# A change to a kernel

A Trainium2 kernel in raw Bass. Each change is traced through the code before it is run; then its result is given, and at the end why.

## The inputs

From the reference program:

~~~python
kernel_name = 'mk_perceiver_d4_seqx_r8_1b890d'
~~~

The reference program's inputs, by name, type and shape:

~~~text
x: float32 [1, 64, 128]
ctx_768: float32 [1, 6272, 96]
mask_BxS_bf1: bool [1, 64]
mask_BxS2_bf1: bool [1, 6272]
L0_xattn_Wq: float32 [128, 128]
L0_xattn_bq: float32 [128]
L0_xattn_Wk: float32 [96, 128]
L0_xattn_bk: float32 [128]
L0_xattn_Wv: float32 [96, 128]
L0_xattn_bv: float32 [128]
L0_xattn_Wo: float32 [128, 128]
L0_xattn_bo: float32 [128]
L0_xattn_ln_gamma: float32 [128]
L0_xattn_ln_beta: float32 [128]
L0_attn_ln0_g: float32 [128]
L0_attn_ln0_b: float32 [128]
L0_attn_ln1_g: float32 [128]
L0_attn_ln1_b: float32 [128]
L0_attn_time_decay: float32 [128]
L0_attn_time_first: float32 [128]
L0_attn_tm_k: float32 [128]
L0_attn_tm_v: float32 [128]
L0_attn_tm_r: float32 [128]
L0_attn_Wk: float32 [128, 128]
L0_attn_Wv: float32 [128, 128]
L0_attn_Wr: float32 [128, 128]
L0_attn_Wo: float32 [128, 128]
L0_attn_cm_k: float32 [128]
L0_attn_cm_r: float32 [128]
L0_attn_Wck: float32 [128, 512]
L0_attn_Wcv: float32 [512, 128]
L0_attn_Wcr: float32 [128, 128]
L0_ffn_w_router: float32 [128, 8]
L0_ffn_w1: float32 [8, 128, 512]
L0_ffn_b1: float32 [8, 512]
L0_ffn_w2: float32 [8, 512, 128]
L0_ffn_b2: float32 [8, 128]
L1_xattn_Wq: float32 [128, 128]
L1_xattn_bq: float32 [128]
L1_xattn_Wk: float32 [128, 96]
L1_xattn_bk: float32 [128]
L1_xattn_Wv: float32 [128, 96]
L1_xattn_bv: float32 [128]
L1_xattn_Wo: float32 [128, 128]
L1_xattn_bo: float32 [128]
L1_attn_w_qkv: float32 [128, 192]
L1_attn_w_o: float32 [128, 128]
L1_ffn_clip_x: float32 [1]
L1_ffn_clip_down: float32 [1]
L1_ffn_w_gate: float32 [352, 128]
L1_ffn_w_up: float32 [352, 128]
L1_ffn_w_down: float32 [128, 352]
L2_xattn_Wq: float32 [128, 128]
L2_xattn_Wk: float32 [96, 128]
L2_xattn_Wv: float32 [96, 128]
L2_xattn_W_film_in: float32 [128, 256]
L2_xattn_b_film_in: float32 [256]
L2_xattn_W_film_out: float32 [128, 256]
L2_xattn_b_film_out: float32 [256]
L2_xattn_g_norm_in: float32 [128]
L2_xattn_b_norm_in: float32 [128]
L2_xattn_g_norm_out: float32 [128]
L2_xattn_b_norm_out: float32 [128]
L2_xattn_g_ffn: float32 [128]
L2_xattn_b_ffn: float32 [128]
L2_xattn_W1: float32 [128, 512]
L2_xattn_b1: float32 [512]
L2_xattn_W2: float32 [512, 128]
L2_xattn_b2: float32 [128]
L2_xattn_log_dt: float32 [128]
L2_xattn_A_re: float32 [128, 64]
L2_xattn_A_im: float32 [128, 64]
L2_xattn_C_re: float32 [128, 64]
L2_xattn_C_im: float32 [128, 64]
L2_xattn_D_skip: float32 [128]
L2_xattn_mod_gate: float32 []
L2_attn_w_q: float32 [128, 128]
L2_attn_b_q: float32 [128]
L2_attn_w_k: float32 [128, 128]
L2_attn_b_k: float32 [128]
L2_attn_w_v: float32 [128, 128]
L2_attn_b_v: float32 [128]
L2_attn_w_o: float32 [128, 128]
L2_attn_b_o: float32 [128]
L2_ffn_in_proj_w: float32 [384, 128]
L2_ffn_in_proj_b: float32 [384]
L2_ffn_out_proj_w: float32 [128, 128]
L2_ffn_out_proj_b: float32 [128]
L2_ffn_ln1_g: float32 [128]
L2_ffn_ln1_b: float32 [128]
L2_ffn_ln2_g: float32 [128]
L2_ffn_ln2_b: float32 [128]
L2_ffn_w_group: float32 [128, 4]
L2_ffn_b_group: float32 [4]
L2_ffn_w_expert: float32 [4, 128, 2]
L2_ffn_b_expert: float32 [4, 2]
L2_ffn_w1: float32 [8, 128, 256]
L2_ffn_b1: float32 [8, 256]
L2_ffn_w2: float32 [8, 256, 128]
L2_ffn_b2: float32 [8, 128]
L3_xattn_Wq: float32 [128, 128]
L3_xattn_bq: float32 [128]
L3_xattn_Wkv: float32 [256, 96]
L3_xattn_bkv: float32 [256]
L3_xattn_Wo: float32 [128, 128]
L3_xattn_bo: float32 [128]
L3_attn_w_dec_attn: float32 [128, 128]
L3_attn_w_out: float32 [128, 256]
L3_attn_b_out: float32 [128]
L3_ffn_Wfc_s: float32 [128, 512]
L3_ffn_bfc_s: float32 [512]
L3_ffn_Wproj_s: float32 [512, 128]
L3_ffn_bproj_s: float32 [128]
L3_ffn_Wr: float32 [128, 8]
L3_ffn_Wfc: float32 [8, 128, 512]
L3_ffn_bfc: float32 [8, 512]
L3_ffn_Wproj: float32 [8, 512, 128]
L3_ffn_bproj: float32 [8, 128]
~~~

## The kernel

This version passes the check below. Parts that the changes do not touch are left out, as marked.

~~~python
from contextlib import ExitStack
from itertools import count, islice
import concourse.bass as bass
from concourse import mybir
import numpy as np
F32 = mybir.dt.float32
BF16 = mybir.dt.bfloat16
F16 = mybir.dt.float16
I32 = mybir.dt.int32
U8 = mybir.dt.uint8
ACT = mybir.ActivationFunctionType
ALU = mybir.AluOpType
AX_X = mybir.AxisListType.X
T = 64
C = 128
H = 16
DH = C // H
G = 4
HG = H // G
KEYS = 6272
CTX = 96
KT_TILES = KEYS // 128
CHUNK = 512
CHUNKS = -(-KEYS // CHUNK)
SUPER = 896
SUPERS = KEYS // SUPER
TPS = SUPER // 128
HALF = SUPER // 2
E = 8
# ... lines 30 to 35 left out
LN_EPS = 1e-5
SCALE = DH ** -0.5
# ... lines 38 to 43 stand in the diff
EARLY1 = [4, 2, 4, 2, 0]
EARLY3 = [2, 1, 1, 0, 4, 0, 2, 2, 2]
MAX_SUPERS = [3, 2, 2]
BIAS_ROW = 4096.0
QUERY_GAIN = 2.0 ** 9
# ... lines 49 to 90 left out
SMALL = ["consts", "l0x", "l0a", "l0f", "l1x", "l1a", "l1f", "l2x", "l2a", "l2f", "l3x", "l3a", "l3f"]
def width(pack):
    return sum(cols for _, _, cols in PACKS[pack])
def column(pack, name):
    at = 0
    for n, rows, cols in PACKS[pack]:
# ... lines 97 to 102 left out
        self.sem, self.base, self.order, self.sent = sem, 0, [], 0
    def stage(self, *names):
        assert self.sent == len(self.order), self.order[self.sent:]
        self.base += len(self.order)
        self.order, self.sent = list(names), 0
    def mark(self, name):
        assert self.order[self.sent] == name, (self.order[self.sent], name)
        self.sent += 1
        return self.sem, 1
    def at(self, name):
        return self.sem, self.base + self.order.index(name) + 1
class Chain:
    def __init__(self, engine, sem):
        self.engine, self.sem, self.n = engine, sem, 0
    def __call__(self, ins):
        self.n += 1
        ins.then_inc(self.sem, 1)
        self.engine.wait_ge(self.sem, self.n)
def spread(ap, axis, shape):
    return ap.unsqueeze(axis).to_broadcast(shape)
class Memory:
    def __init__(self, nc, ctx, dram):
        self.nc, self.ctx, self.dram = nc, ctx, dram
        def sb(name, shape, dt=F32):
            return ctx.enter_context(nc.sbuf_tensor(name, shape, dt))
        self.sem = lambda name: ctx.enter_context(nc.semaphore(name))
        self.homes = {}
        self.psum = ctx.enter_context(nc.psum_tensor("psum", [128, 8, 512], F32))
        self.x = sb("x", [T, C])
        self.wide = sb("wide", [128, 2 * KEYS])
        self.ctx_t = sb("ctx_t", [CTX + 2, KEYS])
        self.ring = sb("ring", [128, KT_TILES * CTX])
        self.values = sb("values", [128, KT_TILES * TILE_VALUES + 32 - PAIR])
        self.value_pairs = self.values[:, 0:KT_TILES * TILE_VALUES].rearrange("p (n r) -> p n r", r=PAIR)
        self.experts = sb("experts", [128, width("experts3")])
        self.ctx_top = sb("ctx_top", [CTX + 1, SUPERS + 1])
        self.rows = sb("rows", [T, width("rows")])
        self.packs = {}
# ... lines 141 to 150 left out
        self.ones = sb("ones", [128, 128])
        self.kernel_reversed = sb("kernel_reversed", [C, T])
        self.xn = sb("xn", [T, C])
        self.stats = sb("stats", [T, 6])
# ... lines 155 to 161 stand in the diff
        self.pool_done = Events(self.sem("pool_done"))
        self.ones_row = self.sem("ones_row")
# ... lines 164 to 169 left out
    def w(self, pack, name):
        at, rows, cols = column(pack, name)
        return self.packs[pack][0:rows, at:at + cols]
    def row(self, name):
        at, _, cols = column("rows", name)
        return self.rows[:, at:at + cols]
# ... lines 176 to 179 left out
def dve_moments(mem, source, event, slot=0):
    nc, step = mem.nc, mem.dve_step
# ... lines 182 to 188 left out
def dve_normalised(mem, out, source, when):
    mem.nc.vector.wait_ge(*mem.pool_done.at(when))
    return mem.nc.vector.tensor_scalar(out, source, mem.moments[:, 0:1], mem.rstd[:, 1:2],
                                       ALU.subtract, ALU.mult)
def load_context(mem, sp):
# ... lines 194 to 201 stand in the diff
    pool.memset(mem.value_pairs[:, :, 2 * DH:PAIR], 1.0).then_inc(event, 1)
class EarlyValues:
    def __init__(self, mem, pack):
        self.mem, self.pack = mem, pack
        self.projected, self.copied = mem.sem(f"{pack}_early_projected"), mem.sem(f"{pack}_early_copied")
        self.units_projected = self.units_copied = 0
    def tiles(self, unit):
        first = unit // 2 * TPS + unit % 2 * 4
        tiles = range(first, first + (3 if unit % 2 else 4))
        return tiles, self.mem.psum[:, 5 + unit % 2, 0:len(tiles) * C]
    def pe(self, pe, count):
        for unit in range(self.units_projected, self.units_projected + count):
# ... lines 214 to 220 stand in the diff
                last = self.mem.nc.tensor.matmul(
                    bank[:, i * C:(i + 1) * C], self.mem.ctx_t[0:CTX + 1, t * 128:(t + 1) * 128],
# ... lines 223 to 225 left out
    def act(self, act, count):
        for unit in range(self.units_copied, self.units_copied + count):
            tiles, bank = self.tiles(unit)
            act.wait_ge(self.projected, unit + 1)
            self.mem.nc.scalar.activation(
                self.mem.value_pairs[:, tiles[0] * PAIRS:(tiles[-1] + 1) * PAIRS, 0:2 * DH],
                bank.rearrange("p (n r) -> p n r", r=2 * DH), ACT.Identity).then_inc(self.copied, 1)
        self.units_copied += count
def load_pack(mem, sp, pack):
    sp.dma_start(mem.packs[pack][:, :], mem.dram[pack]).then_inc(mem.loaded[pack], 16)
def load_later(mem, sp):
    for pack in ["l0a", "l0f"]:
        load_pack(mem, sp, pack)
    sp.dma_start(mem.experts[:, 0:width("experts0")], mem.dram["experts0"]).then_inc(mem.loaded["experts0"], 16)
    for pack in ["l1x", "l1a", "l1f", "l3f"]:
        load_pack(mem, sp, pack)
def stage_load(mem):
    nc, dram = mem.nc, mem.dram
    constants_set = mem.sem("constants_set")
    with nc.Block(no_gpsimd_drain=True) as block:
# ... lines 246 to 252 stand in the diff
                .then_inc(mem.loaded["rows_first"], 16)
            load_context(mem, sp)
        @block.vector
# ... lines 256 to 262 stand in the diff
    step = mem.dve_step
    pack = "l0x"
    ps = mem.psum
    ident = mem.w("consts", "ident")
    four_heads = mem.w("consts", "four_heads")
    NUMERATOR_BANK, DEN_BANK, Y_BANK, O_BANK = 1, 2, 0, 3
    RING, PROBS = 2, 4
    HALVES = 2 * SUPERS
# ... lines 271 to 291 stand in the diff
    parts_of_keys = mem.experts[:, 0:KEYS].bitcast(F16).rearrange("p (u n k) -> p u n k", u=SUPERS, n=2)
    probs = mem.ring[:, 0:PROBS * H * T].rearrange("p (b n) -> p b n", b=PROBS)
# ... lines 294 to 296 left out
    with ExitStack() as local:
        def sb(name, shape, dt=F32):
            return local.enter_context(nc.sbuf_tensor(f"{pack}_{name}", shape, dt))
        keys_abs = sb("keys_abs", [CTX + 1, C])
        key_gain, exp_gain = sb("key_gain", [C, 1]), sb("exp_gain", [C, 1])
        bound, power, inverse = sb("bound", [C, 1]), sb("power", [C, 1]), sb("inverse", [C, 1])
        zeros16 = sb("zeros16", [1, 4 * T], BF16)
        xnT = sb("xnT", [C, T])
        QT = sb("QT", [C, T])
        Qbd = sb("Qbd", [C, HG, T])
        Q_high, Q_low = sb("Q_high", [C, HG * T], F16), sb("Q_low", [C, HG * T], F16)
        Q_stack = sb("Q_stack", [C, G, HG * T], F16)
        OT = sb("OT", [C, 2, T])
        weighed, rden = sb("weighed", [C, 2, 2, T]), sb("rden", [C, 2, T])
        residual = sb("residual", [T, C])
# ... lines 312 to 317 stand in the diff
            @block.sync
            def _(sp):
                sp.dma_start(mem.packs["consts"][:, CONSTS_FIRST:], mem.dram["consts"][:, CONSTS_FIRST:])\
                    .then_inc(mem.loaded["consts"], 16)
# ... lines 322 to 336 stand in the diff
            def _(pe):
                def keys(n):
                    if n >= 2:
                        pe.wait_ge(low_ready, n - 1)
                        pe.wait_ge(squares_ready, n - 1)
                    nc.tensor.matmul(ps[:, 1 + n % 2, 0:HALF], mem.w(pack, "Wk"),
                                     mem.ctx_t[0:CTX + 1, n * HALF:(n + 1) * HALF], start=True, stop=True)\
                        .then_inc(keys_projected, 1)
                def values(u):
                    if u >= 2:
                        pe.wait_ge(values_copied, u - 1)
                    for j in range(TPS):
                        key = u * SUPER + j * 128
                        last = nc.tensor.matmul(ps[:, 4 + 2 * (u % 2) + j // 4, (j % 4) * C:(j % 4 + 1) * C],
                                                mem.ctx_t[0:CTX + 1, key:key + 128], mem.w(pack, "Wv"),
                                                start=True, stop=True)
                    last.then_inc(values_projected, 1)
# ... lines 354 to 402 stand in the diff
                        last = nc.tensor.matmul(ps[:, 4 + pair + g // 2, (g % 2) * 256:(g % 2 + 1) * 256],
                                                stack[0:STACK, u, g, j * 128:(j + 1) * 128],
                                                Q_stack[0:STACK, g, :], start=True, stop=True)
                    last.then_inc(scores_ready, 1)
                def weigh(t):
                    pe.wait_ge(probs_ready, t + 1)
                    for pair in range(PAIRS):
                        quarter, half, at = pair % 4, pair // 4, t * TILE_VALUES + pair * PAIR
                        last = nc.tensor.matmul(
                            ps[32 * quarter:32 * quarter + 32, O_BANK, 128 * half:128 * half + 128],
                            mem.values[:, at:at + 32], probs[:, t % PROBS, 2 * T * pair:2 * T * (pair + 1)],
                            start=False, stop=t == KT_TILES - 1 and half == 1)
                    last.then_inc(pv_done, 1)
# ... lines 416 to 425 stand in the diff
                for t in range(0, KT_TILES, 2):
                    pair = range(t, min(t + 2, KT_TILES))
# ... lines 428 to 434 stand in the diff
                pe.wait_ge(*dve_done.at("weighed"))
                for a in range(2):
                    nc.tensor.matmul(ps[:, DEN_BANK, 0:2 * T], own_sum[:, a, :], weighed[:, a, :, :],
                                     start=a == 0, stop=a == 1)
                for a in range(2):
# ... lines 440 to 445 stand in the diff
                                            stop=b == 1)
                last.then_inc(*pe_done.mark("projected"))
            @block.scalar
            def _(act):
                def square(n):
                    u, half = n // 2, slice((n % 2) * HALF, (n % 2 + 1) * HALF)
# ... lines 452 to 456 left out
                def high(n):
                    u, half = n // 2, slice((n % 2) * HALF, (n % 2 + 1) * HALF)
                    nc.scalar.activation(parts_of_keys[:, u, 0, half], ps[:, 1 + n % 2, 0:HALF], ACT.Identity,
                                         scale=key_gain[:, :]).then_inc(high_ready, 1)
                def copy_values(u):
                    bank = 4 + 2 * (u % 2)
                    act.wait_ge(values_projected, u + 1)
                    nc.scalar.activation(mem.value_pairs[:, u * TPS * PAIRS:(u + 1) * TPS * PAIRS, 0:2 * DH],
# ... lines 465 to 483 stand in the diff
                        act.wait_ge(scales_ready, u + 1)
# ... lines 485 to 490 left out
                    if j in (3, 5) and u + AHEAD < SUPERS:
# ... lines 492 to 507 stand in the diff
            @block.vector
            def _(dve):
                v = nc.vector
                def high(n):
                    u, half = n // 2, slice((n % 2) * HALF, (n % 2 + 1) * HALF)
                    dve.wait_ge(squares_ready, n + 1)
                    v.tensor_scalar(parts_of_keys[:, u, 0, half], ps[:, 1 + n % 2, 0:HALF], key_gain[:, :], None,
                                    ALU.mult).then_inc(high_ready, 1)
                def low(n):
                    u, half = n // 2, slice((n % 2) * HALF, (n % 2 + 1) * HALF)
                    dve.wait_ge(high_ready, n + 1)
# ... lines 519 to 528 stand in the diff
                                    ALU.mult).then_inc(scales_ready, 1)
                def context_top(piece):
                    dve.wait_ge(mem.loaded[f"ctx{piece}"], 16)
                    for u in range(*CTX_PIECES[piece]):
                        ins = v.tensor_reduce(mem.ctx_top[:, u:u + 1], mem.ctx_t[0:CTX + 1, u * SUPER:(u + 1) * SUPER],
                                              AX_X, ALU.max, apply_absolute_value=True)
                    return ins
                dve.wait_ge(mem.loaded["x"], 16)
                dve_moments(mem, mem.x[:, :], "var")
                v.memset(zeros16[:, :], 0.0)
                dve.wait_ge(mem.loaded[pack], 16)
# ... lines 540 to 607 stand in the diff
                    .then_inc(*dve_done.mark("weighed"))
# ... lines 609 to 621 left out
def stage_long_attention(mem, level):
    nc = mem.nc
    pe_done, act_done, dve_done, pool_done = mem.pe_done, mem.act_done, mem.dve_done, mem.pool_done
    step = mem.dve_step
    pack = f"l{level}x"
    ps = mem.psum
    ident = mem.w("consts", "ident")
    four_heads = mem.w("consts", "four_heads")
# ... lines 630 to 632 left out
    HALVES = 2 * SUPERS
    STACK = 98
    BATCHES = [(0, 2), (2, 4), (4, 6), (6, 7)]
    PER_BATCH = 13
    N_CHUNKS = len(MAX_SUPERS)
# ... lines 638 to 640 left out
    first = [(n, s) for n in range(2 * MAX_SUPERS[0]) for s in range(2)]
# ... lines 642 to 659 left out
    def sem(name):
        return mem.sem(f"{pack}_{name}")
    keys_projected, high_ready, low_ready = sem("keys_projected"), sem("high_ready"), sem("low_ready")
    stacked = [sem(f"stacked{b}") for b in range(len(BATCHES))]
# ... lines 664 to 671 left out
    def stacked_with(u):
        return stacked[next(b for b, (lo, hi) in enumerate(BATCHES) if lo <= u < hi)], 16 * PER_BATCH
# ... lines 674 to 677 left out
    stack = mem.wide[:, :].bitcast(F16).rearrange("p (u g k) -> p u g k", u=SUPERS, g=G)
    parts_of_keys = mem.experts[:, 0:KEYS].bitcast(F16).rearrange("p (u n k) -> p u n k", u=SUPERS, n=2)
# ... lines 680 to 686 left out
    with ExitStack() as local:
        def sb(name, shape, dt=F32):
            return local.enter_context(nc.sbuf_tensor(f"{pack}_{name}", shape, dt))
        key_gain, query_gain = sb("key_gain", [C, 1]), sb("query_gain", [C, 1])
        exp_gain, gain = sb("exp_gain", [C, 1]), sb("gain", [C, 1])
        power, inverse = sb("power", [C, 1]), sb("inverse", [C, 1])
        q_top, q_top1 = sb("q_top", [C, 1]), sb("q_top1", [1, 1])
        spare = mem.experts[:, KEYS:KEYS + 12 * T]
        keys_abs = spare[0:CTX + 1, 10 * T:12 * T]
        xnT, QT = spare[:, 0:T], spare[:, T:2 * T]
        Qbd = spare[:, 2 * T:6 * T].rearrange("p (h t) -> p h t", t=T)
        Q_high, Q_low = spare[:, 6 * T:8 * T].bitcast(F16), spare[:, 8 * T:10 * T].bitcast(F16)
        Q_stack = sb("Q_stack", [STACK, N_CHUNKS, G, HG * T], F16)
# ... lines 700 to 709 left out
        weighed, rden = sb("weighed", [C, 2, 2, T]), sb("rden", [C, 2, T])
        residual = sb("residual", [T, C])
        with nc.Block(no_gpsimd_drain=True) as block:
            @block.sync
            def _(sp):
                for b, (lo, hi) in enumerate(BATCHES):
                    sp.wait_ge(high_ready, 2 * hi)
                    sp.wait_ge(low_ready, 2 * hi)
                    for g in range(G):
                        for block_row, part in enumerate([0, 1, 0]):
                            sp.dma_start(stack[32 * block_row:32 * block_row + 32, lo:hi, g, :],
                                         parts_of_keys[32 * g:32 * g + 32, lo:hi, part, :]).then_inc(stacked[b], 16)
# ... lines 722 to 769 left out
                nc.tensor.transpose(ps[0:C, 0, 0:T], mem.xn[:, :], ident[0:T, 0:T]).then_inc(*pe_done.mark("xnT"))
                project_more(1)
                pe.wait_ge(*dve_done.at("xnT"))
                nc.tensor.matmul(ps[0:C, 0, 256:320], mem.w(pack, "Wq"), xnT[:, :], start=True, stop=True)\
# ... lines 774 to 909 left out
            def _(pool):
                pool_rstd(mem, "var", "rstd")
# ... lines 912 to 953 left out
                v.tensor_copy(xnT[:, :], ps[0:C, 0, 0:T]).then_inc(*dve_done.mark("xnT"))
# ... lines 955 to 1076 left out
                    v.tensor_copy(gathered, last_sums).then_inc(*dve_done.mark("weighed"))
# ... lines 1078 to 1085 left out
def stage_rwkv(mem):
    nc = mem.nc
    pe_done, act_done, dve_done, pool_done = mem.pe_done, mem.act_done, mem.dve_done, mem.pool_done
    step = mem.dve_step
    ps = mem.psum
    ident = mem.w("consts", "ident")
# ... lines 1092 to 1096 left out
    def w(name):
        return mem.w("l0a", name)
    with ExitStack() as local:
        def sb(name, shape, dt=F32):
            return local.enter_context(nc.sbuf_tensor("l0a_" + name, shape, dt))
# ... lines 1102 to 1170 left out
            def _(pool):
                pool_rstd(mem, "var", "rstd")
                pool_rstd(mem, "a_var", "a_rstd")
                pool_rstd(mem, "c_var", "c_rstd")
# ... lines 1175 to 1251 left out
        self.mem, self.name, self.n, self.chunks, self.function = mem, name, experts, hidden // C, function
# ... lines 1253 to 1265 left out
        lo, hi = b * self.per_bank, min(self.n, (b + 1) * self.per_bank)
# ... lines 1267 to 1279 left out
        mem, nc = self.mem, self.mem.nc
# ... lines 1281 to 1286 left out
        mem, nc, w = self.mem, self.mem.nc, self.chunks
# ... lines 1288 to 1311 left out
        mem, v = self.mem, self.mem.nc.vector
# ... lines 1313 to 1326 left out
        mem, v, ch = self.mem, self.mem.nc.vector, self.chunks
# ... lines 1328 to 1339 left out
        mem = self.mem
# ... lines 1341 to 1343 left out
    v, step = mem.nc.vector, mem.dve_step
# ... lines 1345 to 1352 left out
    v, step = mem.nc.vector, mem.dve_step
# ... lines 1354 to 1357 left out
def stage_topk_experts(mem, level):
    nc = mem.nc
    pe_done, act_done, dve_done, pool_done = mem.pe_done, mem.act_done, mem.dve_done, mem.pool_done
    step = mem.dve_step
    name = f"l{level}f"
    n_experts = E + (level == 3)
    ps = mem.psum
# ... lines 1365 to 1371 left out
    with ExitStack() as local:
        def sb(label, shape, dt=F32):
            return local.enter_context(nc.sbuf_tensor(f"{name}_{label}", shape, dt))
        experts = Experts(mem, sb, name, n_experts, HID, ACT.Gelu_apprx_tanh, (w1, w2))
        xnT = sb("xnT", [C, T])
        scores, top, total = sb("scores", [T, E]), sb("top", [T, 1]), sb("total", [T, 1])
        padded, work, best, mask = sb("padded", [T, 16]), sb("work", [T, 16]), sb("best", [T, 8]), sb("mask", [T, E])
# ... lines 1379 to 1393 left out
            def _(act):
                act.wait_ge(*dve_done.at("scores"))
                nc.scalar.activation(padded[:, 0:E], scores[:, :], ACT.Exp).then_inc(*act_done.mark("exp"))
                experts.act_hidden(act)
            @block.gpsimd
            def _(pool):
                pool_rstd(mem, "var", "rstd")
# ... lines 1401 to 1407 left out
                v.tensor_copy(xnT[:, :], ps[0:C, 0, 0:T]).then_inc(*dve_done.mark("xnT"))
# ... lines 1409 to 1431 left out
    DVE = ["Qbd", "less_max", "probs", "PT", "OT"]
    def __init__(self, mem, sb, mask):
        self.mem, self.mask = mem, mask
        self.QT, self.KT, self.V = sb("QT", [C, T]), sb("KT", [C, T]), sb("V", [T, C])
        at = iter(range(self.RING, mem.ring.shape[1], HG * T))
# ... lines 1437 to 1439 left out
        self.Qbd, self.weighted, self.S, self.P = ring(1), ring(1), ring(2), ring(2)
# ... lines 1441 to 1444 left out
        nc, mem, ps = self.mem.nc, self.mem, self.mem.psum
# ... lines 1446 to 1467 left out
        mem = self.mem
# ... lines 1469 to 1471 left out
        mem, shape = self.mem, [C, HG, T]
# ... lines 1473 to 1476 left out
        mem, v, step, ps = self.mem, self.mem.nc.vector, self.mem.dve_step, self.mem.psum
# ... lines 1478 to 1503 left out
    pe_done, act_done, dve_done, pool_done = mem.pe_done, mem.act_done, mem.dve_done, mem.pool_done
    step, ps = mem.dve_step, mem.psum
    ident = mem.w("consts", "ident")
# ... lines 1507 to 1515 left out
        xnT = sb("xnT", [C, T])
        qkv = sb("qkv", [T, (QK + G) * DH])
        squares, unit = sb("squares", [T, QK, DH]), sb("unit", [T, QK, DH])
        sums, norms, half = sb("sums", [T, QK]), sb("norms", [T, QK]), sb("half", [T, QK])
# ... lines 1520 to 1523 left out
            def _(sp):
                sp.wait_ge(mem.mask_row, 1)
                sp.dma_start(mem.ctx_t[CTX + 1:CTX + 2, :].rearrange("o (n k) -> o n k", n=KT_TILES), mem.mask_bias[:, :])\
                    .then_inc(mem.loaded["mask"], 16)
# ... lines 1528 to 1530 left out
                nc.tensor.transpose(ps[0:C, 0, 0:T], mem.xn[:, :], ident[0:T, 0:T]).then_inc(*pe_done.mark("xnT"))
# ... lines 1532 to 1544 left out
            def _(act):
                heads.act(act)
            @block.gpsimd
            def _(pool):
                pool_rstd(mem, "var", "rstd")
                pool_power(mem, norms[:, :], sums[:, :], half[:, :], dve_done.at("squares"), "norms")
# ... lines 1551 to 1560 left out
                v.tensor_copy(xnT[:, :], ps[0:C, 0, 0:T]).then_inc(*dve_done.mark("xnT"))
# ... lines 1562 to 1565 left out
                v.tensor_reduce(sums[:, :], squares[:, :, :], AX_X, ALU.add).then_inc(*dve_done.mark("squares"))
# ... lines 1567 to 1591 left out
    pe_done, act_done, dve_done, pool_done = mem.pe_done, mem.act_done, mem.dve_done, mem.pool_done
    step, ps = mem.dve_step, mem.psum
    ident = mem.w("consts", "ident")
# ... lines 1595 to 1655 left out
            def _(act):
                act.wait_ge(mem.loaded["l1f"], 16)
                at, _, _ = column("l1f", "clip_x")
                nc.scalar.activation(clips[:, :], mem.packs["l1f"][:, at:at + 2], ACT.Exp, scale=-1.0)\
                    .then_inc(*act_done.mark("clips"))
                act.wait_ge(*pe_done.at("gate_up"))
                nc.scalar.activation(silu[:, :], ps[0:T, 5, 0:FFQ], ACT.Silu).then_inc(*act_done.mark("silu"))
            @block.gpsimd
            def _(pool):
                pool_rstd(mem, "var", "rstd")
# ... lines 1666 to 1729 left out
    pe_done, act_done, dve_done, pool_done = mem.pe_done, mem.act_done, mem.dve_done, mem.pool_done
    step, ps = mem.dve_step, mem.psum
# ... lines 1732 to 1737 left out
    def w(name):
        return mem.w("l2a", name)
# ... lines 1740 to 1747 left out
            def _(sp):
                sp.dma_start(mem.experts[:, 0:width("experts2")], mem.dram["experts2"])\
                    .then_inc(mem.loaded["experts2"], 16)
# ... lines 1751 to 1766 left out
            def _(act):
                heads.act(act)
                early.act(act, sum(EARLY3[0:4]))
            @block.gpsimd
            def _(pool):
                pool_rstd(mem, "var", "rstd")
                pool_value_ones(mem, mem.value_ones)
                pool.wait_ge(mem.value_ones, 2)
# ... lines 1775 to 1806 left out
    def w(name):
        return mem.w("l2f", name)
# ... lines 1809 to 1852 left out
            def _(act):
                heads.act(act)
                early.act(act, sum(EARLY3[4:8]))
                act.wait_ge(*dve_done.at("scores"))
                nc.scalar.activation(exps[:, :], scores[:, :], ACT.Exp).then_inc(*act_done.mark("gate_exps"))
                early.act(act, EARLY3[8])
                experts.act_hidden(act)
            @block.gpsimd
            def _(pool):
                pool_rstd(mem, "var", "rstd")
                pool_rstd(mem, "mid_var", "mid_rstd")
                pool_rstd(mem, "out_var", "out_rstd")
# ... lines 1865 to 1967 left out
            def _(act):
                act.wait_ge(*dve_done.at("less_max"))
                nc.scalar.activation(P[:, :], S[:, :], ACT.Exp, accum_out=total[:, :])\
                    .then_inc(*act_done.mark("exps"))
                act.wait_ge(*dve_done.at("out"))
                nc.scalar.activation(out[:, :], out[:, :], ACT.Tanh).then_inc(*act_done.mark("tanh"))
            @block.gpsimd
            def _(pool):
                pool_rstd(mem, "var", "rstd")
# ... lines 1977 to 2033 left out
        def w(name):
            return mem.w("l2x", name)
# ... lines 2036 to 2154 left out
    def w(name):
        return mem.w("l2x", name)
# ... lines 2157 to 2187 left out
            def _(sp):
                for name in ["l2a", "l2f", "l3a"]:
                    load_pack(mem, sp, name)
                sp.dma_start(token8[:, :], mem.dram["token_mask"].to_broadcast([C, T])).then_inc(masks_loaded, 16)
                sp.dma_start(ctx_tiles, mem.dram["ctx_tiles"]).then_inc(tiles_loaded, 16)
                sp.wait_ge(tiles_loaded, 16)
# ... lines 2194 to 2293 left out
            def _(pool):
                pool_rstd(mem, "var", "rstd")
                pool_rstd(mem, "a_var", "a_rstd")
                state_kernel.pool(pool)
                pool_rstd(mem, "x_mid_var", "h_rstd")
                pool_rstd(mem, "out_var", "out_rstd")
# ... lines 2300 to 2411 left out
        def _(sp):
            sp.dma_start(mem.dram["out"], mem.x[:, :]).then_inc(stored, 16)
            sp.wait_ge(stored, 16)
            for pack in SMALL:
                sp.wait_ge(mem.loaded[pack], 16)
# ... lines 2417 to 2568 left out
~~~

## The check

Each version is built for the chip and then run in the instruction-level simulator with its race detector on. The run must end, and the outputs must be finite and agree with the reference within bounds. A version can fail by a data race, a semaphore race, a deadlock, NaN or inf, wrong values, a read of memory that it has not written, or a refusal by the build. The simulator fills memory that was never written with NaN and refuses most reads of bytes that still belong to an earlier tile.

## Change 1, to the kernel above

~~~diff
--- before.py
+++ after.py
@@ -38,6 +38,7 @@
 LOWEST = -3.0e38
 CTX_PIECES = [(0, 2), (2, 4), (4, 6), (6, 7)]
 CONSTS_FIRST = 128 + HG
+WARMING = 5
 PAIRS = H // 2
 PAIR = 2 * DH + 1
 TILE_VALUES = PAIRS * PAIR
@@ -155,7 +156,7 @@
         self.moments = sb("moments", [T, 2])
         self.rstd = sb("rstd", [T, 2])
         self.loaded = {p: self.sem("loaded_" + p) for p in
-                       SMALL + ["x", "consts_first", "rows_first", "ctx0", "ctx1", "ctx2", "ctx3", "mask", "rows", "experts0", "experts2", "experts3"]}
+                       SMALL + ["x", "consts_first", "rows_first", "l0x_rest", "ctx0", "ctx1", "ctx2", "ctx3", "mask", "rows", "experts0", "experts2", "experts3"]}
         self.pe_done = Events(self.sem("pe_done"))
         self.act_done = Events(self.sem("act_done"))
         self.dve_done = Events(self.sem("dve_done"))
@@ -194,8 +195,12 @@
     for n, (lo, hi) in enumerate(CTX_PIECES):
         piece = slice(lo * SUPER, hi * SUPER)
         sp.dma_start(mem.ctx_t[0:CTX, piece], mem.dram["ctx_t"][:, piece]).then_inc(mem.loaded[f"ctx{n}"], 16)
-def pool_ones_row(mem):
-    mem.nc.gpsimd.memset(mem.ctx_t[CTX:CTX + 1, :], 1.0).then_inc(mem.ones_row, 1)
+def ones_row(mem, engine, half):
+    engine.memset(mem.ctx_t[CTX:CTX + 1, half * KEYS // 2:(half + 1) * KEYS // 2], 1.0).then_inc(mem.ones_row, 1)
+def warm(mem, pe, count):
+    for _ in range(count):
+        mem.nc.tensor.matmul(mem.psum[:, 2, 0:512], mem.ones[:, :], spread(mem.ones[:, :], 1, [128, 4, 128]),
+                             start=True, stop=True)
 def pool_value_ones(mem, event):
     pool = mem.nc.gpsimd
     mem.pool_step(pool.memset(mem.values[:, KT_TILES * TILE_VALUES:], 0.0))
@@ -214,7 +219,7 @@
             tiles, bank = self.tiles(unit)
             if unit == 0:
                 pe.wait_ge(self.mem.loaded[self.pack], 16)
-                pe.wait_ge(self.mem.ones_row, 1)
+                pe.wait_ge(self.mem.ones_row, 2)
             if unit >= 2:
                 pe.wait_ge(self.copied, unit - 1)
             for i, t in enumerate(tiles):
@@ -246,7 +251,7 @@
         @block.sync
         def _(sp):
             sp.dma_start(mem.x[:, :], dram["x"]).then_inc(mem.loaded["x"], 16)
-            load_pack(mem, sp, "l0x")
+            sp.dma_start(mem.packs["l0x"][:, 0:3 * C], dram["l0x"][:, 0:3 * C]).then_inc(mem.loaded["l0x"], 16)
             sp.dma_start(mem.packs["consts"][:, 0:CONSTS_FIRST], dram["consts"][:, 0:CONSTS_FIRST])\
                 .then_inc(mem.loaded["consts_first"], 16)
             sp.dma_start(mem.rows[:, 0:C], dram["rows"][:, 0:C].to_broadcast([T, C]))\
@@ -256,7 +261,16 @@
         def _(dve):
             nc.vector.memset(mem.ones[:, :], 1.0).then_inc(constants_set, 1)
             nc.vector.memset(mem.minus_half[:, :], -0.5).then_inc(constants_set, 1)
+            ones_row(mem, nc.vector, 0)
             dve.wait_ge(constants_set, 2)
+            dve.wait_ge(mem.ones_row, 1)
+        @block.gpsimd
+        def _(pool):
+            ones_row(mem, nc.gpsimd, 1)
+        @block.tensor
+        def _(pe):
+            pe.wait_ge(constants_set, 1)
+            warm(mem, pe, WARMING)
 def stage_first_attention(mem):
     nc = mem.nc
     pe_done, act_done, dve_done, pool_done = mem.pe_done, mem.act_done, mem.dve_done, mem.pool_done
@@ -271,21 +285,27 @@
     STACK = 96
     PARTS = 12
     AHEAD = 3
-    act_done.stage()
+    BATCHES = [(0, 1), (1, 3), (3, 5), (5, 7)]
+    blocks = [(g, block_row) for g in range(G) for block_row in range(3)]
+    OF_SCALAR = [(g, 2) for g in range(G)]
+    OF_SYNC = [[block for block in blocks if b or block not in OF_SCALAR] for b in range(len(BATCHES))]
+    act_done.stage("Q_stack")
     pe_done.stage("xnT", "Qp", "QT", "key_bound", "own", "projected")
-    dve_done.stage("var", "xn", "xnT", "q_sum", "Qn", "QT", "bounds", "key_gain", "Q_stack", "weighed",
+    dve_done.stage("var", "xn", "xnT", "q_sum", "Qn", "QT", "Q_parts", "bounds", "key_gain", "weighed",
                    "OT", "out_var", "x")
     pool_done.stage("rstd", "q_rsqrt", "out_rstd")
     def sem(name):
         return mem.sem(f"{pack}_{name}")
     keys_projected, high_ready, low_ready = sem("keys_projected"), sem("high_ready"), sem("low_ready")
-    stacked = [sem(f"stacked{u}") for u in range(SUPERS)]
+    stacked = [sem(f"stacked{b}") for b in range(len(BATCHES))]
+    rows_ready, turned = sem("rows_ready"), sem("turned")
+    def stacked_with(u):
+        return stacked[next(b for b, (lo, hi) in enumerate(BATCHES) if lo <= u < hi)], 16 * PARTS
     values_projected, values_copied = sem("values_projected"), sem("values_copied")
     scores_ready, probs_ready = sem("scores_ready"), sem("probs_ready")
     pv_done = sem("pv_done")
     squares_ready, norms_ready = sem("squares_ready"), sem("norms_ready")
-    key_sums_ready, key_rsqrt_ready, scales_ready = (
-        sem("key_sums_ready"), sem("key_rsqrt_ready"), sem("scales_ready"))
+    key_rsqrt_ready, scales_ready = sem("key_rsqrt_ready"), sem("scales_ready")
     def tiles_of(u):
         return slice(u * TPS, (u + 1) * TPS)
     stack = mem.wide[:, :].bitcast(F16).rearrange("p (u g k) -> p u g k", u=SUPERS, g=G)
@@ -312,6 +332,7 @@
         Qp, Qn, sq = sb("Qp", [T, C]), sb("Qn", [T, C]), sb("sq", [T, C])
         q_sum, q_rsqrt = sb("q_sum", [T, 1]), sb("q_rsqrt", [T, 1])
         squares = mem.experts[:, KEYS:KEYS + 2 * SUPER].rearrange("p (n k) -> p n k", n=2)
+        norm_rows = mem.experts[0:64, KEYS + 2 * SUPER:KEYS + 2 * SUPER + 512]            .rearrange("q (p t) -> q p t", t=4)
         key_sums, key_scale = sb("key_sums", [128, KT_TILES]), sb("key_scale", [128, KT_TILES])
         z, zn = sb("z", [T, C]), sb("zn", [T, C])
         with nc.Block(no_gpsimd_drain=True) as block:
@@ -322,15 +343,34 @@
                 sp.dma_start(mem.rows[:, C:], mem.dram["rows"][:, C:].to_broadcast([T, width("rows") - C]))\
                     .then_inc(mem.loaded["rows"], 16)
                 sp.dma_start(mem.mask8[:, :], mem.dram["context_mask"]).then_inc(mem.loaded["mask"], 16)
-                for u in range(SUPERS):
-                    sp.wait_ge(high_ready, 2 * u + 2)
-                    sp.wait_ge(low_ready, 2 * u + 2)
-                    for g in range(G):
-                        for block_row, part in enumerate([0, 1, 0]):
-                            sp.dma_start(stack[32 * block_row:32 * block_row + 32, u, g, :],
-                                         parts_of_keys[32 * g:32 * g + 32, u, part, :]).then_inc(stacked[u], 16)
+                sp.dma_start(mem.packs["l0x"][:, 3 * C:], mem.dram["l0x"][:, 3 * C:])\
+                    .then_inc(mem.loaded["l0x_rest"], 16)
+                def turn_norms(u):
+                    sp.wait_ge(rows_ready, u + 1)
+                    for quarter, first, tiles in [(0, 0, 4), (1, 4, 3)]:
+                        sp.dma_start(key_sums[:, u * TPS + first:u * TPS + first + tiles],
+                                     norm_rows[32 * quarter:32 * quarter + 1, :, 0:tiles]).then_inc(turned, 16)
+                def stack_keys(b):
+                    lo, hi = BATCHES[b]
+                    sp.wait_ge(high_ready, 2 * hi)
+                    sp.wait_ge(low_ready, 2 * hi)
+                    for g, block_row in OF_SYNC[b]:
+                        sp.dma_start(stack[32 * block_row:32 * block_row + 32, lo:hi, g, :],
+                                     parts_of_keys[32 * g:32 * g + 32, lo:hi, block_row % 2, :]).then_inc(stacked[b], 16)
+                turn_norms(0)
+                stack_keys(0)
+                turn_norms(1)
+                stack_keys(1)
+                turn_norms(2)
+                turn_norms(3)
+                stack_keys(2)
+                turn_norms(4)
+                turn_norms(5)
+                stack_keys(3)
+                turn_norms(6)
                 for semaphore in stacked:
                     sp.wait_ge(semaphore, 16 * PARTS)
+                sp.wait_ge(turned, 32 * SUPERS)
                 sp.wait_ge(norms_ready, SUPERS)
                 load_later(mem, sp)
             @block.tensor
@@ -354,49 +394,51 @@
                 def norms(u):
                     pe.wait_ge(squares_ready, 2 * u + 2)
                     if u:
-                        pe.wait_ge(key_sums_ready, u)
-                    for j in range(TPS):
-                        t = u * TPS + j
-                        last = nc.tensor.matmul(ps[:, 0, 384 + t:385 + t], squares[:, u % 2, j * 128:(j + 1) * 128],
-                                                mem.ones[:, 0:1], start=True, stop=True)
+                        pe.wait_ge(rows_ready, u)
+                    for quarter, first, tiles in [(0, 0, 4), (1, 4, 3)]:
+                        last = nc.tensor.matmul(ps[32 * quarter:32 * quarter + 32, 0, 0:128 * tiles], mem.ones[:, 0:32],
+                                                squares[:, u % 2, 128 * first:128 * (first + tiles)],
+                                                start=True, stop=True)
                     last.then_inc(norms_ready, 1)
+                warm(mem, pe, 2)
+                pe.wait_ge(mem.loaded["consts_first"], 16)
+                pe.wait_ge(*dve_done.at("xn"))
+                nc.tensor.transpose(ps[0:C, 3, 0:T], mem.xn[:, :], ident[0:T, 0:T]).then_inc(*pe_done.mark("xnT"))
                 pe.wait_ge(mem.loaded[pack], 16)
-                pe.wait_ge(mem.ones_row, 1)
+                pe.wait_ge(mem.ones_row, 2)
                 pe.wait_ge(mem.loaded["ctx0"], 16)
                 values(0)
-                pe.wait_ge(mem.loaded["consts_first"], 16)
-                pe.wait_ge(*dve_done.at("xn"))
-                nc.tensor.transpose(ps[0:C, 0, 0:T], mem.xn[:, :], ident[0:T, 0:T]).then_inc(*pe_done.mark("xnT"))
+                pe.wait_ge(*dve_done.at("xnT"))
+                nc.tensor.matmul(ps[0:T, 3, 192:320], xnT[:, :], mem.w(pack, "Wq"), start=True, stop=True)\
+                    .then_inc(*pe_done.mark("Qp"))
                 values(1)
-                pe.wait_ge(*dve_done.at("xnT"))
-                nc.tensor.matmul(ps[0:T, 0, 192:320], xnT[:, :], mem.w(pack, "Wq"), start=True, stop=True)\
-                    .then_inc(*pe_done.mark("Qp"))
                 pe.wait_ge(mem.loaded["ctx1"], 16)
                 values(2)
                 pe.wait_ge(*dve_done.at("Qn"))
-                nc.tensor.transpose(ps[0:C, 0, 320:384], Qn[:, :], ident[0:T, 0:T]).then_inc(*pe_done.mark("QT"))
-                values(3)
+                nc.tensor.transpose(ps[0:C, 3, 320:384], Qn[:, :], ident[0:T, 0:T]).then_inc(*pe_done.mark("QT"))
                 keys(0)
                 keys(1)
+                values(3)
+                norms(0)
                 pe.wait_ge(mem.loaded["ctx2"], 16)
                 values(4)
+                values(5)
                 pe.wait_ge(*dve_done.at("bounds"))
-                nc.tensor.matmul(ps[:, 0, 64:192], mem.ones[0:CTX + 1, :], keys_abs[:, :], start=True, stop=True)\
+                nc.tensor.matmul(ps[:, 3, 64:192], mem.ones[0:CTX + 1, :], keys_abs[:, :], start=True, stop=True)\
                     .then_inc(*pe_done.mark("key_bound"))
-                values(5)
                 pe.wait_ge(mem.loaded["ctx3"], 16)
                 values(6)
                 keys(2)
-                pe.wait_ge(*dve_done.at("key_gain"))
-                norms(0)
-                for n in range(3, 2 * AHEAD):
+                keys(3)
+                norms(1)
+                for n in range(4, 2 * AHEAD):
                     keys(n)
-                pe.wait_ge(*dve_done.at("Q_stack"))
+                pe.wait_ge(*act_done.at("Q_stack"))
                 pe.wait_ge(values_copied, SUPERS)
                 pe.wait_ge(mem.value_ones, 1)
                 def scores(t):
                     u, j, pair = t // TPS, t % TPS, 2 * (t % RING)
-                    pe.wait_ge(stacked[u], 16 * PARTS)
+                    pe.wait_ge(*stacked_with(u))
                     if t >= RING:
                         pe.wait_ge(probs_ready, t - RING + 1)
                     for g in range(G):
@@ -416,10 +458,11 @@
                 def prepare(t):
                     for tile in (t, t + 1):
                         u, j = tile // TPS, tile % TPS
-                        if j == 0 and u + 1 < SUPERS:
-                            norms(u + 1)
+                        if j == 0 and u + 2 < SUPERS:
+                            norms(u + 2)
                         if j in (2, 4) and u + AHEAD < SUPERS:
                             keys(2 * (u + AHEAD) + j // 4)
+                pe.wait_ge(*dve_done.at("key_gain"))
                 nc.tensor.matmul(ps[:, O_BANK, 0:4 * T], zeros16[:, 0:128], zeros16[:, :], start=True, stop=False)
                 scores(0)
                 scores(1)
@@ -428,7 +471,8 @@
                     for tile in pair:
                         if tile + 2 < KT_TILES:
                             scores(tile + 2)
-                    prepare(t)
+                        if tile == t:
+                            prepare(t)
                     for tile in pair:
                         weigh(tile)
                 pe.wait_ge(mem.loaded["consts"], 16)
@@ -440,6 +484,7 @@
                     last = nc.tensor.matmul(ps[:, NUMERATOR_BANK, 0:2 * T], own_head[:, a, :], weighed[:, a, :, :],
                                             start=a == 0, stop=a == 1)
                 last.then_inc(*pe_done.mark("own"))
+                pe.wait_ge(mem.loaded["l0x_rest"], 16)
                 pe.wait_ge(*dve_done.at("OT"))
                 for b in range(2):
                     last = nc.tensor.matmul(ps[0:T, Y_BANK, 0:C], OT[:, b, :], wo_halves[:, b, :], start=b == 0,
@@ -465,19 +510,29 @@
                                          ps[:, bank:bank + 2, :].rearrange("p b n -> p (b n)")[:, 0:SUPER]
                                          .rearrange("p (n r) -> p n r", r=2 * DH), ACT.Identity)\
                         .then_inc(values_copied, 1)
-                for u in range(4):
+                for u in range(3):
                     copy_values(u)
                 square(0)
                 square(1)
+                copy_values(3)
+                act.wait_ge(*dve_done.at("Q_parts"))
+                for g in range(G):
+                    for block_row, part in enumerate([Q_high, Q_high, Q_low]):
+                        ins = nc.scalar.activation(Q_stack[32 * block_row:32 * block_row + 32, g, :],
+                                                   part[32 * g:32 * g + 32, :], ACT.Identity)
+                ins.then_inc(*act_done.mark("Q_stack"))
                 copy_values(4)
                 act.wait_ge(*dve_done.at("key_gain"))
                 high(0)
                 high(1)
                 copy_values(5)
+                act.wait_ge(low_ready, 2)
+                for g, block_row in OF_SCALAR:
+                    act.dma_start(stack[32 * block_row:32 * block_row + 32, 0:1, g, :],
+                                  parts_of_keys[32 * g:32 * g + 32, 0:1, 0, :]).then_inc(stacked[0], 16)
                 copy_values(6)
                 for n in range(2, 2 * AHEAD):
                     square(n)
-                    high(n)
                 for t in range(KT_TILES):
                     u, j, pair = t // TPS, t % TPS, 2 * (t % RING)
                     if j == 0:
@@ -492,16 +547,15 @@
                         square(2 * (u + AHEAD) + j // 4)
             @block.gpsimd
             def _(pool):
-                pool_ones_row(mem)
+                pool.wait_ge(mem.ones_row, 2)
                 pool_rstd(mem, "var", "rstd")
-                pool.wait_ge(mem.ones_row, 1)
                 pool.wait_ge(*pool_done.at("rstd"))
                 pool_value_ones(mem, mem.value_ones)
                 pool.wait_ge(mem.value_ones, 1)
                 pool_power(mem, q_rsqrt[:, :], q_sum[:, :], mem.minus_half[0:T, 0:1],
                            dve_done.at("q_sum"), "q_rsqrt")
                 for u in range(SUPERS):
-                    pool.wait_ge(key_sums_ready, u + 1)
+                    pool.wait_ge(turned, 32 * (u + 1))
                     nc.gpsimd.tensor_tensor(key_scale[:, tiles_of(u)], key_sums[:, tiles_of(u)],
                                             mem.minus_half[:, tiles_of(u)], ALU.pow).then_inc(key_rsqrt_ready, 1)
                 pool_rstd(mem, "out_var", "out_rstd")
@@ -519,10 +573,14 @@
                     v.scalar_tensor_tensor(out=parts_of_keys[:, u, 1, half], in0=ps[:, 1 + n % 2, 0:HALF],
                                            scalar=key_gain[:, :], in1=parts_of_keys[:, u, 0, half],
                                            op0=ALU.mult, op1=ALU.subtract).then_inc(low_ready, 1)
-                def take_key_sums(u):
+                def take_norms(u):
                     dve.wait_ge(norms_ready, u + 1)
-                    v.tensor_scalar(key_sums[:, tiles_of(u)], ps[:, 0, 384:384 + KT_TILES][:, tiles_of(u)],
-                                    1e-24, None, ALU.max).then_inc(key_sums_ready, 1)
+                    if u:
+                        dve.wait_ge(turned, 32 * u)
+                    v.tensor_scalar(norm_rows[0:64, :, 0:3].rearrange("q p t -> q t p"),
+                                    ps[0:64, 0, 0:384].rearrange("q (t p) -> q t p", t=3), 1e-24, None, ALU.max)
+                    v.tensor_scalar(norm_rows[0:32, :, 3], ps[0:32, 0, 384:512], 1e-24, None, ALU.max)\
+                        .then_inc(rows_ready, 1)
                 def scale_keys(u):
                     dve.wait_ge(key_rsqrt_ready, u + 1)
                     v.tensor_scalar(key_scale[:, tiles_of(u)], key_scale[:, tiles_of(u)], exp_gain[:, :], None,
@@ -540,68 +598,65 @@
                 step(v.tensor_scalar(keys_abs[:, :].bitcast(I32), mem.w(pack, "Wk").bitcast(I32), MAGNITUDE_BITS,
                                      None, ALU.bitwise_and))
                 dve_normalised(mem, mem.xn[:, :], mem.x[:, :], "rstd").then_inc(*dve_done.mark("xn"))
-                dve.wait_ge(mem.ones_row, 1)
+                dve.wait_ge(mem.ones_row, 2)
+                dve.wait_ge(*pe_done.at("xnT"))
+                v.tensor_copy(xnT[:, :], ps[0:C, 3, 0:T]).then_inc(*dve_done.mark("xnT"))
                 context_top(0)
-                dve.wait_ge(*pe_done.at("xnT"))
-                v.tensor_copy(xnT[:, :], ps[0:C, 0, 0:T]).then_inc(*dve_done.mark("xnT"))
                 dve.wait_ge(mem.loaded["rows_first"], 16)
                 dve.wait_ge(*pe_done.at("Qp"))
-                step(v.tensor_tensor(Qp[:, :], ps[0:T, 0, 192:320], mem.row("l0x_bq"), ALU.add))
+                step(v.tensor_tensor(Qp[:, :], ps[0:T, 3, 192:320], mem.row("l0x_bq"), ALU.add))
                 step(v.tensor_tensor(sq[:, :], Qp[:, :], Qp[:, :], ALU.mult))
                 step(v.tensor_reduce(q_sum[:, :], sq[:, :], AX_X, ALU.add))
                 v.tensor_scalar(q_sum[:, :], q_sum[:, :], 1e-24, None, ALU.max)\
                     .then_inc(*dve_done.mark("q_sum"))
-                context_top(1)
                 dve.wait_ge(*pool_done.at("q_rsqrt"))
                 v.tensor_scalar(Qn[:, :], Qp[:, :], q_rsqrt[:, :], None, ALU.mult)\
                     .then_inc(*dve_done.mark("Qn"))
+                context_top(1)
+                dve.wait_ge(*pe_done.at("QT"))
+                v.tensor_scalar(QT[:, :], ps[0:C, 3, 320:384], SCALE * QUERY_GAIN, None, ALU.mult)\
+                    .then_inc(*dve_done.mark("QT"))
+                dve.wait_ge(mem.loaded["consts_first"], 16)
+                dve.wait_ge(*dve_done.at("QT"))
+                step(v.tensor_tensor(Qbd[:, :, :], spread(QT[:, :], 1, [C, HG, T]),
+                                     spread(four_heads, 2, [C, HG, T]), ALU.mult))
+                whole = Qbd[:, :, :].rearrange("p h t -> p (h t)")
+                step(v.tensor_copy(Q_high[:, :], whole))
+                v.tensor_tensor(Q_low[:, :], whole, Q_high[:, :], ALU.subtract).then_inc(*dve_done.mark("Q_parts"))
                 context_top(2)
-                dve.wait_ge(*pe_done.at("QT"))
-                v.tensor_scalar(QT[:, :], ps[0:C, 0, 320:384], SCALE * QUERY_GAIN, None, ALU.mult)\
-                    .then_inc(*dve_done.mark("QT"))
                 step(context_top(3))
                 step(v.tensor_reduce(mem.ctx_top[:, SUPERS:SUPERS + 1], mem.ctx_top[:, 0:SUPERS], AX_X, ALU.max))
                 v.tensor_scalar(keys_abs[:, :], keys_abs[:, :], mem.ctx_top[:, SUPERS:SUPERS + 1], None, ALU.mult)\
                     .then_inc(*dve_done.mark("bounds"))
-                dve.wait_ge(mem.loaded["consts_first"], 16)
-                dve.wait_ge(*dve_done.at("QT"))
-                step(v.tensor_tensor(Qbd[:, :, :], spread(QT[:, :], 1, [C, HG, T]),
-                                     spread(four_heads, 2, [C, HG, T]), ALU.mult))
+                take_norms(0)
                 dve.wait_ge(*pe_done.at("key_bound"))
-                step(v.tensor_reduce(bound[:, :], ps[:, 0, 64:192], AX_X, ALU.max))
+                step(v.tensor_reduce(bound[:, :], ps[:, 3, 64:192], AX_X, ALU.max))
                 step(v.tensor_scalar(power[:, :], bound[:, :], 1e-30, None, ALU.max))
                 bits = power[:, :].bitcast(I32)
                 step(v.tensor_scalar(bits, bits, EXPONENT_BITS, None, ALU.bitwise_and))
                 step(v.reciprocal(inverse[:, :], power[:, :]))
                 v.tensor_scalar(key_gain[:, :], inverse[:, :], 2.0 ** 13, None, ALU.mult)\
                     .then_inc(*dve_done.mark("key_gain"))
-                whole = Qbd[:, :, :].rearrange("p h t -> p (h t)")
-                step(v.tensor_copy(Q_high[:, :], whole))
                 dve.wait_ge(*dve_done.at("key_gain"))
                 low(0)
                 low(1)
-                step(v.tensor_tensor(Q_low[:, :], whole, Q_high[:, :], ALU.subtract))
-                v.tensor_scalar(exp_gain[:, :], power[:, :], 2.0 ** -13 / QUERY_GAIN, None, ALU.mult)
-                for g in range(G):
-                    for block_row, part in enumerate([Q_high, Q_high, Q_low]):
-                        ins = v.tensor_copy(Q_stack[32 * block_row:32 * block_row + 32, g, :],
-                                            part[32 * g:32 * g + 32, :])
-                ins.then_inc(*dve_done.mark("Q_stack"))
-                dve.wait_ge(*dve_done.at("Q_stack"))
-                low(2)
-                take_key_sums(0)
-                low(3)
-                scale_keys(0)
-                for n in range(4, 2 * AHEAD):
+                step(v.tensor_scalar(exp_gain[:, :], power[:, :], 2.0 ** -13 / QUERY_GAIN, None, ALU.mult))
+                for n in range(2, 2 * AHEAD):
+                    high(n)
                     low(n)
+                    if n == 2:
+                        scale_keys(0)
+                    if n == 3:
+                        take_norms(1)
+                scale_keys(1)
                 dve.wait_ge(mem.loaded["rows"], 16)
                 step(v.tensor_tensor(residual[:, :], Qp[:, :], mem.row("l0x_bo"), ALU.add))
-                for u in range(1, SUPERS):
-                    take_key_sums(u)
-                    scale_keys(u)
-                    for n in range(2 * (u + AHEAD - 1), min(2 * (u + AHEAD), HALVES)):
+                for u in range(2, SUPERS):
+                    take_norms(u)
+                    for n in range(2 * (u + AHEAD - 2), min(2 * (u + AHEAD - 1), HALVES)):
                         high(n)
                         low(n)
+                    scale_keys(u)
                 dve.wait_ge(pv_done, KT_TILES)
                 v.tensor_copy(weighed[:, :, :, :].rearrange("p a b q -> p b a q"),
                               ps[:, O_BANK, 0:4 * T].rearrange("p (b a q) -> p b a q", b=2, a=2))\
~~~

### Trace

1. Hunks in order.
- `WARMING`; semaphore `l0x_rest`.
- `ones_row(mem, engine, half)` replaces the Pool memset of row 96 of `ctx_t`; `warm` writes PSUM bank 2.
- `EarlyValues.pe` waits `ones_row` for 2.
- The first `l0x` load covers columns 0:384. DVE and Pool each set half the row, and PE warms.
- Stage lists, `BATCHES`, `stacked` by batch, `rows_ready`, `turned`; `norm_rows` in `experts`.
- SP turns norms and stacks batches.
- PE writes norms as rows in bank 0, the Q path moves to bank 3, and `prepare` runs two units ahead.
- ACT builds `Q_stack` and issues four DMAs; Pool waits `turned`; DVE takes `high` from n=2.

2. `ones_row` geometry: KEYS // 2 is 3136, so half 0 is columns 0:3136 and half 1 is 3136:6272. The two writes are disjoint and cover the row; the context DMAs write rows 0:96 only. The bytes are sound.

3. Who increments and who waits on `mem.ones_row`? DVE's memset adds 1 and Pool's memset adds 1, final value 2. Pool waits for nothing before its memset, and DVE waits for nothing before its own, so no line orders the two increments. The waits for 2 (PE, DVE and Pool in the attention stage, `EarlyValues`) need both, and name one state.
The remaining wait is `dve.wait_ge(mem.ones_row, 1)` at the end of DVE's load block. Does it name one increment? It follows DVE's own memset, but value 1 may come from Pool's memset while DVE's is in flight, or from DVE's while Pool's is in flight. Two increments from two engines can each meet it. The preceding `dve.wait_ge(constants_set, 2)` covers only two earlier DVE memsets and does not order Pool. The overview page of the Trainium skill says each engine has its own instruction stream and that they synchronise only through semaphores. This stays open as a fault, whatever later waits do for the data.

4. `constants_set`, waited for 1 by PE: both increments come from DVE in FIFO order, and the first is the memset of `ones`. The warm matmuls read only `ones`, so that wait has one meaning. Bank 2 is then rewritten by `keys(1)` on the same engine with `start=True`; nobody reads the warm output.

5. `turned`: two DMAs of 16 per unit. Could unit u+1's increments fill a wait for unit u? `turn_norms(u+1)` waits `rows_ready` for u+2, and `take_norms(u+1)` first waits `turned` for 32(u+1). All 32 of unit u have landed by then, and every wait is a full multiple of 32. That also guards `norm_rows` against overwriting.

6. Norm values. `ones[:, 0:32]` gives M=32 at partitions 0 and 32 of bank 0, 512 and 384 columns. DVE writes `[0:64, :, 0:3]` from columns 0:384 and `[0:32, :, 3]` from 384:512. SP reads row 0 with 4 tiles and row 32 with 3, so `key_sums[p, 7u+t]` receives key 128t+p. All bytes read were written. `norms(u)` waits `rows_ready` for u, incremented by the later of two FIFO DVE reads. The source `[1, 128, tiles]` into `[128, tiles]` resembles the kept mask DMA, whose sides also differ by a leading 1. `norm_rows` ends at column 6272+1792+512 = 8576; `width("experts3")` is left out, so its bound is not judged.

7. Bank 3. `xnT` goes to 0:64, then `Qp` after DVE's `xnT`, then `QT` after `Qn`, then `key_bound` after `bounds`, which follows DVE's read of `QT`. The zero matmul into `O_BANK` follows `dve_done.at("key_gain")`, after the bound is reduced. PE and DVE never hold it at once.

8. Banks 1 and 2. DVE `high(n)` waits `squares_ready` n+1, so it does not read beside ACT's square; `keys(n)` waits `low_ready` and `squares_ready` n-1. For n=0 and 1 ACT does `high`, and `low` waits `high_ready`. DVE's first `high(2)` follows `low(1)`, which waited for both of ACT's increments; the mixed `high_ready` is therefore ordered, unlike `ones_row`.

9. Deadlock in the prologue? PE reaches `norms(0)` after `values(3)`; ACT has run three copies and two squares, so it proceeds. DVE's `take_norms(0)` follows `bounds`, and PE's `key_bound` waits `bounds` after `values(5)`, which needs four copies. ACT's `copy_values(3)` precedes its wait for `Q_parts`, which DVE marks before `bounds`. `values(6)` needs five copies, and `copy_values(4)` precedes ACT's wait for `key_gain`. `scale_keys(0)` needs `turned` 32, and SP's `turn_norms(0)` comes before any stacking. `take_norms(1)` needs `norms(1)`, after `keys(3)`, whose `low_ready` 2 is met. `square` has unseen lines, so its own waits are not judged.

10. Middle and last trips. `norms(2)` runs in `prepare(0)` after `scores(2)`; `scores(2)` needs `probs_ready` 1, whose scale came from `scale_keys(0)`. `keys(6)` runs in `prepare(2)`, `keys(7)` in `prepare(4)`. At u=3 DVE makes halves 8 and 9; SP has `turn_norms(3)` before `stack_keys(2)`, which needs 10. At u=5 halves 12 and 13 finish, so `stack_keys(3)` sees 14 before `turn_norms(6)`. At u=6 the half range is empty. No cycle appears in the printed lines.

11. `stacked[0]`: SP issues 8 blocks, ACT 4, so 12×16 = 192, and it is waited only at 192. ACT's DMAs follow `low_ready` 2, which implies its own `high(0)` and `high(1)` finished. Other batches issue all 12 on SP. `load_later` waits all `stacked` and `turned` 224 before overwriting `experts`.

12. Event order matches: DVE marks `QT`, `Q_parts`, `bounds`, `key_gain`; ACT marks `Q_stack`. `l0x_rest` is waited by PE before `wo_halves`. The placement of the weights within the first 384 columns is left out.

13. Weighing: data orders, banks, counts and progress close in the printed lines. The one open fault is step 3, present on every schedule as an ambiguity: a wait for 1 on a semaphore with unordered increments from DVE and Pool. Because later waits ask for 2, no data race or wrong value should follow, so the forecast is a report by the race detector on the semaphore `ones_row`.

Verdict before the run: it fails with a semaphore race (chance of passing: 24 in 100).

### Result

The version failed with a semaphore race.

~~~text
SemaphoreRace: DVE (I-79) waits for semaphore $130 ones_row >= 1, which can be met by Pool (I-69) (incremented it to 1) and also by DVE (I-64) (incremented it to 2): on hardware the wait may pass after either.
~~~

## Trying a fix

Step 3 found this fault. DVE's wait (I-79) for `ones_row` >= 1 closes the load block; Pool's half-row memset (I-69) brought the count to 1 and DVE's own (I-64) to 2, and either could have come first. Waiting for 2 counts both.

~~~diff
--- before.py
+++ after.py
@@ -264,5 +264,5 @@
             ones_row(mem, nc.vector, 0)
             dve.wait_ge(constants_set, 2)
-            dve.wait_ge(mem.ones_row, 1)
+            dve.wait_ge(mem.ones_row, 2)
         @block.gpsimd
         def _(pool):
~~~

Two increments are made in all, so a wait for 2 has one meaning, as the other waits on `ones_row` already do. Pool's memset waits for nothing, so DVE cannot deadlock there. The mixed counts of `high_ready`, `turned` and `stacked[0]` hold as traced. The remaining risk is a second fault that this early report hid, such as the unseen body of `square`. Chance of passing: 80 in 100.

The patched version passed the check.

The run confirms the repair: the wait for 2 names one state, and no second fault showed; the patched version was not run on a chip. The patch cures the fault and keeps both memset halves. DVE now ends its load block only after Pool's half too. Its printed uses of the row come after a later wait for 2, so the patch makes this wait exact and guards no printed read that was unguarded before.

## Why change 1 failed

The deciding rule comes from the message: where two increments have no order between them, a wait must not be one that either can meet. Before the change a single Pool memset made the only increment, so every wait for 1 had one meaning. In the printed lines no use of the row rests on this early wait, since the others ask for 2; a chip would likely have been unharmed by its early pass (not run).

The trace in hindsight. Step 3 decided the case: "Two increments from two engines can each meet it". Step 13 was right that the later waits ask for 2. Recounted and holding: 8 blocks from SP plus 4 from ACT, 12×16 = 192 on `stacked[0]`; 6272+1792+512 = 8576; halves 8 and 9 at u=3; `turned` 32×7 = 224.

Three places rested on left-out lines and were marked so: the bound of `experts` in step 6, `square` in step 9 and the first 384 columns in step 12. The patched version differs from the failing one only in the count of one wait, so its pass settles these doubts for the simulator, not for a chip.

To carry over. When a change splits one write between two engines that both increment one semaphore, recheck every wait on it: a wait for 1 that the single increment once made exact can now be met by either engine, unless one increment is ordered after the other or after the wait, while a wait for 2 needs both.
